# A change to a kernel

A Trainium2 kernel in raw Bass. Each change is traced through the code before it is run; then its result is given, and at the end why.

## The kernel

This version passes the check below. Parts that the changes do not touch are left out, as marked.

~~~python
from contextlib import ExitStack
import concourse.bass as bass
from concourse import mybir
ALU = mybir.AluOpType
ACT = mybir.ActivationFunctionType
F32 = mybir.dt.float32
F16 = mybir.dt.float16
BF16 = mybir.dt.bfloat16
I32 = mybir.dt.int32
X = mybir.AxisListType.X
RMAX = bass.bass_isa.ReduceOp.max
P = 128
# ... lines 13 to 15 left out
A2S = 2.0 ** -9
# ... lines 17 to 19 left out
def build(nc, x, adj, wrow, w1t, b1, gamma, beta, w2t, b2, rw, rb, ew, eb, ow, ob, nw, out):
    N, C, D = x.shape
    DH = w1t.shape[1]
    NE = ew.shape[1]
    CT, KD, KH = C // P, D // P, DH // P
    CG = 2
    assert (C, D, DH, NE) == (512, 256, 512, 4)
    with ExitStack() as ctx:
        def sb(name, shape, dt):
            return ctx.enter_context(nc.sbuf_tensor(name, shape, dt))
# ... lines 30 to 37 stand in the diff
        w2g = sb("w2g", [P, KH, D], F32)
        ewf = sb("ewf", [P, KD, NE * D], F32)
        owf = sb("owf", [P, KD, D], F32)
        rwf = sb("rwf", [P, KD, NE], F32)
        w1h, w1l = sb("w1h", [P, KD, DH], F16), sb("w1l", [P, KD, DH], F16)
        w2h, w2l = sb("w2h", [P, KH, D], F16), sb("w2l", [P, KH, D], F16)
        ewh, ewl = sb("ewh", [P, KD, NE * D], F16), sb("ewl", [P, KD, NE * D], F16)
        owh, owl = sb("owh", [P, KD, D], F16), sb("owl", [P, KD, D], F16)
# ... lines 46 to 53 stand in the diff
        brow = sb("brow", [1, NE * D], F32)
        bwrow = sb("bwrow", [1, D], F32)
        ebias = sb("ebias", [P, NE * D], BF16)
# ... lines 57 to 64 left out
        ksc = sb("ksc", [P, 8], F32)
# ... lines 66 to 70 left out
        tri = sb("tri", [P, CT, NE, NE], F32)
# ... lines 72 to 74 left out
        xin = sb("xin", [P, CT, D], F32)
        adjin = sb("adjin", [P, CT, C], F32)
        h16 = sb("h16", [P, CT, C], F16)
        ht16 = sb("ht16", [P, CT, C], F16)
        wcur = sb("wcur", [P, CT, 3], BF16)
        xbn = sb("xbn", [P, CT, 6], F32)
        xmv = sb("xmv", [P, CT, 2], F32)
# ... lines 82 to 87 stand in the diff
        a1h, a1l = sb("a1h", [P, CT, D], F16), sb("a1l", [P, CT, D], F16)
        a2h, a2l = sb("a2h", [P, KD, C], F16), sb("a2l", [P, KD, C], F16)
# ... lines 90 to 96 left out
        vh, vl = sb("vh", [P, CT, D], F16), sb("vl", [P, CT, D], F16)
        uh, ul = sb("uh", [P, CT, D], F16), sb("ul", [P, CT, D], F16)
        x1 = sb("x1", [P, CT, D], F32)
        ybn = sb("ybn", [P, CT, 6], F32)
        ymv = sb("ymv", [P, CT, 2], F32)
        yve, yrs, ynm, ynb = (sb(n, [P, CT], F32) for n in ("yve", "yrs", "ynm", "ynb"))
        x1k = sb("x1k", [P, CT, D], F32)
        x2 = sb("x2", [P, CT, D], F32)
        x2o = sb("x2o", [P, CT, D], F32)
        xth, xtl = sb("xth", [P, KD, C], F16), sb("xtl", [P, KD, C], F16)
        spare = sb("spare", [P, 1], F32)
        lg = sb("lg", [P, CT, NE], F32)
        ldf, tie, beat = (sb(n, [P, CT, NE, NE], F32) for n in ("ldf", "tie", "beat"))
        rank, lsel, arg, th, wt, mask = (sb(n, [P, CT, NE], F32) for n in ("rank", "lsel", "arg", "th", "wt", "mask"))
        lsum = sb("lsum", [P, CT], F32)
        silu = sb("silu", [P, 4, 512], F32)
        comb = sb("comb", [P, CT, D], F32)
# ... lines 114 to 119 left out
        w_in, c_pool, c_dve, c_act, c_pe = (sem(n) for n in ("w_in", "c_pool", "c_dve", "c_act", "c_pe"))
        x_in, adj_in, out_st = sem("x_in"), sem("adj_in"), sem("out_st")
        ht_rdy, a3_rdy, hnt_rdy = sem("ht_rdy"), sem("a3_rdy"), sem("hnt_rdy")
        a1_rdy, a2_rdy, v_rdy, u_rdy, b3_rdy = (sem(n) for n in ("a1_rdy", "a2_rdy", "v_rdy", "u_rdy", "b3_rdy"))
        xt_rdy, ct_rdy, o_rdy = sem("xt_rdy"), sem("ct_rdy"), sem("o_rdy")
        d_rdy, lg_rdy = sem("d_rdy"), sem("lg_rdy")
        e_rdy = sem("e_rdy")
        ht_cp, a1_hi, relu_dn, hn_dn, hnt_hi, u_hi, x2_dn, sq_dn, xn_dn = (
            sem(n) for n in ("ht_cp", "a1_hi", "relu_dn", "hn_dn", "hnt_hi", "u_hi", "x2_dn", "sq_dn", "xn_dn"))
        a2_hi, v_hi, xt_hi, ct_hi = (sem(n) for n in ("a2_hi", "v_hi", "xt_hi", "ct_hi"))
        xs_hi, th_dn = sem("xs_hi"), sem("th_dn")
        silu_dn = sem("silu_dn")
        h_made, be_max, be_dn, xs_lo, xstat, lg_dn, arg_dn, mask_dn = (
            sem(n) for n in ("h_made", "be_max", "be_dn", "xs_lo", "xstat", "lg_dn", "arg_dn", "mask_dn"))
        d_step = sem("d_step")
        r_step = sem("r_step")
        a1_lo, z_dn, hbn_dn, hstat, hnt_lo, u_lo, x1_dn, ybn_dn, xbn_dn, yf_dn = (
            sem(n) for n in ("a1_lo", "z_dn", "hbn_dn", "hstat", "hnt_lo", "u_lo", "x1_dn", "ybn_dn", "xbn_dn", "yf_dn"))
        ystat = sem("ystat")
        a2_lo, v_lo, xt_lo, ct_lo, y_dn = (sem(n) for n in ("a2_lo", "v_lo", "xt_lo", "ct_lo", "y_dn"))
        comb_st = sem("comb_st")
# ... lines 141 to 147 stand in the diff
            body(eng, 0, True, False, True)
            with eng.Fori(1, N - 1) as g:
# ... lines 150 to 153 left out
        NWEIGHTS = 14
        @block.sync
        def _(sp):
            sp.dma_start(xin[:, :, :], x[0].rearrange("(t p) d -> p t d", p=P)).then_inc(x_in, 16)
            sp.dma_start(adjin[:, :, :], adj[0].rearrange("(t p) e -> p t e", p=P)).then_inc(adj_in, 16)
            for dst, src in (
# ... lines 160 to 162 left out
                (ewf[:, :, :].rearrange("p k (e h) -> p k e h", e=NE), ew.rearrange("(k p) e h -> p k e h", p=P)),
                (owf[:, :, :], ow.rearrange("(k p) h -> p k h", p=P)),
# ... lines 165 to 180 stand in the diff
                        sp.wait_ge(out_rdy, 2 * f + j + 1)
                        sp.dma_start(out[f].rearrange("(t p) d -> p t d", p=P)[:, CG * j:CG * j + CG, :],
                                     outb[:, CG * j:CG * j + CG, :]).then_inc(out_st, 16)
            steps(sp, body, None)
            sp.wait_ge(out_st, 32 * N)
        @block.gpsimd
        def _(gp):
            tt = nc.gpsimd.tensor_tensor
# ... lines 189 to 199 left out
            def root(stat, mv, ve, rs, nm, nb, sem_st, g, per, k, s, stat_per, stat_k):
                gp.wait_ge(stat, stat_per * g + stat_k)
                tt(ve[:, s], mv[:, s, 1], epsln[:, s], ALU.add).then_inc(sem_st, 1)
                tt(nm[:, s], mv[:, s, 0], mone[:, s], ALU.mult).then_inc(sem_st, 1)
                gp.wait_ge(sem_st, per * g + k + 2)
                tt(rs[:, s], ve[:, s], mhalf[:, s], ALU.pow).then_inc(sem_st, 1)
                gp.wait_ge(sem_st, per * g + k + 3)
                tt(nb[:, s], nm[:, s], rs[:, s], ALU.mult).then_inc(sem_st, 1)
            ALL = slice(0, CT)
            def prep_x(g, again=True):
                if again:
# ... lines 211 to 238 stand in the diff
                if ffn:
                    gp.wait_ge(sq_dn, 4 * f + 4)
                    tt(yms[:, :], yss[:, :], invd[:, :], ALU.mult).then_inc(rr_st, 1)
                    gp.wait_ge(rr_st, 3 * f + 1)
                    tt(yme[:, :], yms[:, :], epsrms[:, :], ALU.add).then_inc(rr_st, 1)
# ... lines 244 to 250 stand in the diff
                        gp.wait_ge(yf_dn, 4 * f + CG * j + CG)
                        tt(outb[:, s, :], yf[:, s, :], x1k[:, s, :], ALU.add).then_inc(out_rdy, 1)
                if prep:
                    make_xb(g + 1)
                if ffn:
                    gp.wait_ge(out_st, 32 * f + 32)
            steps(gp, body, None)
# ... lines 258 to 278 stand in the diff
            def hi_rows(dst, src, t, scale, s_hi):
                af(dst, src, ACT.Copy, scale=scale).then_inc(s_hi, 1)
            def expert(act, f, i):
                act.wait_ge(e_rdy, 8 * f + i + 1)
                if i >= 4:
                    act.wait_ge(comb_st, 16 * f + 4 * ((i - 4) // 2) + 4)
                af(silu[:, i % 4, :], bank[E_BANK[i]][:, :], ACT.Silu, scale=ksc[:, 2:3]).then_inc(silu_dn, 1)
# ... lines 286 to 295 left out
            def v_part(act, g, j):
                act.wait_ge(v_rdy, 2 * g + j + 1)
                af(vh[:, CG * j:CG * j + CG, :], bank[V_BANK[j]][:, :].rearrange("p (t d) -> p t d", t=CG),
                   ACT.Copy, scale=VS).then_inc(v_hi, 1)
            def ct_part(act, f, j):
                act.wait_ge(ct_rdy, 2 * f + j + 1)
                af(cth[:, :, 256 * j:256 * j + 256], bank[CT_BANK[j]][:, :].rearrange("p (k c) -> p k c", k=KD),
                   ACT.Copy).then_inc(ct_hi, 1)
            def squares(act, f, j):
                act.wait_ge(y_dn, 2 * f + j + 1)
                for t in range(CG * j, CG * j + CG):
# ... lines 307 to 312 stand in the diff
                    if ffn:
                        act.wait_ge(be_max, g)
                    for k in range(CT):
                        act.wait_ge(ht_rdy, 4 * g + k + 1)
# ... lines 317 to 333 stand in the diff
                        af(xth[:, :, 256 * j:256 * j + 256],
                           bank[XT_BANK[j]][:, :].rearrange("p (k c) -> p k c", k=KD),
                           ACT.Copy, scale=XS).then_inc(xt_hi, 1)
                if conv:
# ... lines 338 to 371 stand in the diff
                if ffn:
                    ct_part(act, f, 0)
                if conv:
                    v_part(act, g, 1)
                if ffn:
                    ct_part(act, f, 1)
                    squares(act, f, 0)
                if conv:
# ... lines 380 to 386 stand in the diff
            steps(act, body, None)
        @block.vector
        def _(dve):
            v = nc.vector
            TT, TS, STT = v.tensor_tensor, v.tensor_scalar, v.scalar_tensor_tensor
            own = sem("dve_setup")
            count = [0]
            def done(ins):
# ... lines 395 to 400 stand in the diff
                    dve.wait_ge(u_rdy, 2 * g)
                TS(h16[:, :, :], adjin[:, :, :], 0.0, None, ALU.not_equal).then_inc(h_made, 1)
            def prep_x_stats(g):
                dve.wait_ge(x_in, 16 * g + 16)
                for t in range(CT):
                    v.bn_stats(xbn[:, t, :], xin[:, t, :]).then_inc(xbn_dn, 1)
# ... lines 407 to 414 left out
            def prep_x_lo(g):
                dve.wait_ge(xs_hi, g + 1)
                STT(xsl[:, :, :], xn[:, :, :], XS, xsh[:, :, :], ALU.mult, ALU.subtract).then_inc(xs_lo, 1)
            prep_h(0, again=False)
            prep_x_stats(0)
            prep_x_aggr(0, again=False)
            done(v.memset(mags[:, :], 0.0))
            done(v.memset(ones[:, :], 1.0))
            done(v.memset(ebias[:, :], 0.0))
            done(v.memset(vbias[:, :], 0.0))
# ... lines 425 to 433 stand in the diff
                if scale != 1.0:
                    done(TS(mags[0:rows, col:col + 1], mags[0:rows, col:col + 1], scale, None, ALU.mult))
            magnitude(0, w1f[:, :, :].rearrange("p k n -> p (k n)"), P, KD * DH, 1.0)
            magnitude(1, w2g[:, :, :].rearrange("p k n -> p (k n)"), P, KH * D, 1.0)
            magnitude(2, ewf[:, :, :].rearrange("p k n -> p (k n)"), P, KD * NE * D, 1.0)
# ... lines 439 to 473 left out
            for i, (full, hi, lo) in enumerate(((w1f, w1h, w1l), (w2g, w2h, w2l), (ewf, ewh, ewl),
                                                (owf, owh, owl), (rwf, rwh, rwl))):
                ins = STT(lo[:, :, :], full[:, :, :], wsc[:, i:i + 1], hi[:, :, :], ALU.mult, ALU.subtract)
                if i < 4:
# ... lines 478 to 494 stand in the diff
            def h_stats(g, t):
                dve.wait_ge(relu_dn, 4 * g + t + 1)
                v.bn_stats(hbn[:, t, :], r[:, t, :]).then_inc(hbn_dn, 1)
            def h_aggr(g, t):
                v.bn_aggr(hmv[:, t, :], hbn[:, t, :]).then_inc(hstat, 1)
            def hnt_part(g, t):
                dve.wait_ge(hnt_hi, 4 * g + t + 1)
                STT(hntl[:, t, :], bank[HNT_BANK[t]][:, :], HS, hnth[:, t, :], ALU.mult, ALU.subtract).then_inc(hnt_lo, 1)
# ... lines 503 to 507 left out
            def ct_part(f, j):
                dve.wait_ge(ct_hi, 2 * f + j + 1)
                s = slice(256 * j, 256 * j + 256)
                TT(ctl[:, :, s], bank[CT_BANK[j]][:, :].rearrange("p (k c) -> p k c", k=KD), cth[:, :, s],
                   ALU.subtract).then_inc(ct_lo, 1)
            def y_part(f, j):
                dve.wait_ge(o_rdy, 2 * f + j + 1)
                if j == 0:
                    dve.wait_ge(x2o_dn, f + 1)
# ... lines 517 to 522 stand in the diff
                    dve.wait_ge(ht_cp, 4 * g + 4)
# ... lines 524 to 546 stand in the diff
                        s = slice(256 * j, 256 * j + 256)
# ... lines 548 to 624 stand in the diff
                    ct_part(f, 1)
                    y_part(f, 0)
                if conv:
# ... lines 628 to 667 stand in the diff
            mm = nc.tensor.matmul
            def three(outp, lh, ll, rh, rl, first, last):
                mm(outp, lh, rh, start=first, stop=False)
                mm(outp, lh, rl, start=False, stop=False)
                return mm(outp, ll, rh, start=False, stop=last)
            pe.wait_ge(w_in, 16 * NWEIGHTS)
            for k in range(KH):
                ins = mm(bank[0][0:1, 0:D], bet[:, k:k + 1], w2f[:, k, :], start=(k == 0), stop=(k == KH - 1))
            ins.then_inc(c_pe, 1)
            def experts(f, t):
                for p in range(2):
                    i = 2 * t + p
                    b = bank[E_BANK[i]][:, :]
                    if i == 2:
                        pe.wait_ge(lg_dn, f + 1)
                    if i >= 3:
                        pe.wait_ge(silu_dn, 8 * f + i - 2)
                    mm(b, ones[:, :], ebias[:, 512 * p:512 * p + 512], start=True, stop=False)
                    for k in range(KD):
                        ins = three(b, xth[:, k, P * t:P * t + P], xtl[:, k, P * t:P * t + P],
                                    ewh[:, k, 512 * p:512 * p + 512], ewl[:, k, 512 * p:512 * p + 512], False, k == KD - 1)
                    ins.then_inc(e_rdy, 1)
# ... lines 690 to 707 left out
            def transposed_comb(f, j):
# ... lines 709 to 711 left out
                for k in range(KD):
                    for t in range(CG):
                        ins = nc.tensor.transpose(bank[CT_BANK[j]][:, 256 * k + P * t:256 * k + P * t + P],
                                                  comb[:, CG * j + t, P * k:P * k + P], ident[:, :])
                ins.then_inc(ct_rdy, 1)
            def out_product(f, j):
                pe.wait_ge(ct_lo, 2 * f + j + 1)
                for t in range(CG * j, CG * j + CG):
                    b = bank[O_BANK[j]][:, D * (t % CG):D * (t % CG) + D]
                    for k in range(KD):
# ... lines 722 to 735 stand in the diff
                    pe.wait_ge(h_made, g + 1)
                    for k in range(CT):
                        if ffn:
# ... lines 739 to 747 stand in the diff
                            ins = nc.tensor.transpose(bank[HT_BANK[k]][:, 0:256].bitcast(F16)[:, P * c:P * c + P],
# ... lines 749 to 756 stand in the diff
                        pe.wait_ge(x1_dn, 4 * g)
                    for t in range(CT):
                        for k in range(CT):
                            ins = mm(bank[D_BANK][:, 4 * t:4 * t + 3], ht16[:, k, P * t:P * t + P], wcur[:, k, :],
                                     start=(k == 0), stop=(k == CT - 1))
                    ins.then_inc(d_rdy, 1)
                if ffn:
                    for j in range(2):
                        pe.wait_ge(x2_dn, 4 * f + CG * j + CG)
                        for k in range(KD):
                            for t in range(CG):
                                ins = nc.tensor.transpose(bank[XT_BANK[j]][:, 256 * k + P * t:256 * k + P * t + P],
# ... lines 769 to 781 stand in the diff
                        for k in range(KD):
                            ins = three(bank[R_BANK][:, NE * t:NE * t + NE], xth[:, k, P * t:P * t + P],
                                        xtl[:, k, P * t:P * t + P], rwh[:, k, :], rwl[:, k, :], k == 0, k == KD - 1)
                    ins.then_inc(lg_rdy, 1)
                    experts(f, 0)
                if conv:
                    pe.wait_ge(a2_lo, 2 * g + 2)
                    for t in range(CT):
                        for k in range(KD):
                            ins = three(bank[A3_BANK[t]][:, :], a2h[:, k, P * t:P * t + P], a2l[:, k, P * t:P * t + P],
# ... lines 792 to 802 stand in the diff
                    transposed_h(g, 3)
                    v_tile(g, 2)
                if ffn:
                    transposed_comb(f, 0)
                if conv:
                    v_tile(g, 3)
                if ffn:
# ... lines 810 to 822 stand in the diff
def kernel(x, adj, L0_gnn_W1, L0_gnn_b1, L0_gnn_gamma, L0_gnn_beta, L0_gnn_W2, L0_gnn_b2, L0_ffn_router_w,
           L0_ffn_router_b, L0_ffn_expert_w, L0_ffn_expert_b, L0_ffn_out_w, L0_ffn_out_b, L0_ffn_norm_w):
# ... lines 825 to 857 left out
~~~

## The check

Each version is built for the chip and then run in the instruction-level simulator with its race detector on. The run must end, and the outputs must be finite and agree with the reference within bounds. A version can fail by a data race, a semaphore race, a deadlock, NaN or inf, wrong values, a read of memory that it has not written, or a refusal by the build. The simulator fills memory that was never written with NaN and refuses most reads of bytes that still belong to an earlier tile. The race detector takes semaphore waits and drains, with what follows from them, as order. Queue order serves between TensorE's matmuls and transposes, except in the row-tile case below; on another engine it does not order a compute instruction's write after an earlier compute instruction's read, whatever the distance. It also counts as data races, when nothing orders them, two engines on one PSUM bank and 32-partition quadrant, reads included; two matmuls from different row tiles of one tiling mode into one bank and quadrant; and two Pool instructions in which different Q7 cores both read or both write the same 16 partitions, the cores being counted from each operand's start partition. A wait on an engine's compute instruction covers its earlier compute instructions. Most reads of SBUF or PSUM bytes last written under another tensor's name are refused, padding included.

## Change 1, to the kernel above

~~~diff
--- before.py
+++ after.py
@@ -30,8 +30,8 @@
         def sem(name):
             return ctx.enter_context(nc.semaphore(name))
         bank = [ctx.enter_context(nc.psum_tensor(f"bank{i}", [P, 512], F32)) for i in range(8)]
-        HT_BANK, A1_BANK, D_BANK, A2_BANK = (0, 2, 3, 1), (0, 2), 4, (3, 1)
-        A3_BANK, HNT_BANK, V_BANK, U_BANK, B3_BANK = (0, 2, 3, 1), (4, 0, 4, 0), (1, 2), (3, 4), (1, 4)
+        HT_BANK, A1_BANK, D_BANK, A2_BANK = (0, 3, 4, 1), (0, 3), 2, (4, 1)
+        A3_BANK, HNT_BANK, V_BANK, U_BANK, B3_BANK = (0, 3, 4, 1), (2, 0, 2, 0), (1, 2), (3, 4), (1, 2)
         XT_BANK, R_BANK, E_BANK, CT_BANK, O_BANK = (5, 6), 7, (5, 6, 7, 5, 6, 7, 5, 6), (7, 5), (6, 7)
         w1f = sb("w1f", [P, KD, DH], F32)
         w2f = sb("w2f", [P, KH, D], F32)
@@ -46,8 +46,7 @@
         rwh, rwl = sb("rwh", [P, KD, NE], F16), sb("rwl", [P, KD, NE], F16)
         gam, bet = sb("gam", [P, KH], F32), sb("bet", [P, KH], F32)
         b1b = sb("b1b", [P, DH], F32)
-        b2b = sb("b2b", [P, CT, D], F32)
-        obb = sb("obb", [P, CT, D], F32)
+        b2b, obb = sb("b2b", [P, D], F32), sb("obb", [P, D], F32)
         nwb = sb("nwb", [P, D], F32)
         rbb = sb("rbb", [P, CT, NE], F32)
         ebrow = sb("ebrow", [1, NE * D], F32)
@@ -82,6 +81,7 @@
         xve, xrs, xnm, xnb = (sb(n, [P, CT], F32) for n in ("xve", "xrs", "xnm", "xnb"))
         xn = sb("xn", [P, CT, D], F32)
         xsh, xsl = sb("xsh", [P, CT, D], F16), sb("xsl", [P, CT, D], F16)
+        xsum = sb("xsum", [P, CT, D], F32)
         xb = sb("xb", [P, CT, D], F32)
         deg, dmax, be = (sb(n, [P, CT], F32) for n in ("deg", "dmax", "be"))
         dsum, dclip, drec, dn, dna, dnb = (sb(n, [P, CT], F32) for n in ("dsum", "dclip", "drec", "dn", "dna", "dnb"))
@@ -141,7 +141,7 @@
         xrs_st, yrs_st = sem("xrs_st"), sem("yrs_st")
         hrs_st = sem("hrs_st")
         rr_st = sem("rr_st")
-        xb_st = sem("xb_st")
+        xs_sum, xb_dn = sem("xs_sum"), sem("xb_dn")
         w_cur, x1_kept, x2o_dn = sem("w_cur"), sem("x1_kept"), sem("x2o_dn")
         out_rdy = sem("out_rdy")
         def steps(eng, body, prep):
@@ -165,16 +165,16 @@
                 (rwf[:, :, :], rw.rearrange("(k p) e -> p k e", p=P)),
                 (ebrow[:, :], eb), (wf[:, :, :], wrow),
                 (b1b[:, :], b1.to_broadcast([P, DH])),
-                (b2b[:, 0, :], b2.to_broadcast([P, D])), (obb[:, 0, :], ob.to_broadcast([P, D])),
+                (b2b[:, :], b2.to_broadcast([P, D])), (obb[:, :], ob.to_broadcast([P, D])),
                 (nwb[:, :], nw.to_broadcast([P, D])), (rbb[:, 0, :], rb.to_broadcast([P, NE])),
             ):
                 sp.dma_start(dst, src).then_inc(w_in, 16)
             def body(sp, g, conv, ffn, prep):
                 if prep:
+                    sp.wait_ge(xs_sum, g + 1)
+                    sp.dma_start(xin[:, :, :], x[g + 1].rearrange("(t p) d -> p t d", p=P)).then_inc(x_in, 16)
                     sp.wait_ge(h_made, g + 1)
                     sp.dma_start(adjin[:, :, :], adj[g + 1].rearrange("(t p) e -> p t e", p=P)).then_inc(adj_in, 16)
-                    sp.wait_ge(xb_st, 2 * g + 2)
-                    sp.dma_start(xin[:, :, :], x[g + 1].rearrange("(t p) d -> p t d", p=P)).then_inc(x_in, 16)
                 if ffn:
                     f = g - 1
                     for j in range(2):
@@ -211,28 +211,32 @@
                     gp.wait_ge(d_rdy, g)
                 root(xstat, xmv, xve, xrs, xnm, xnb, xrs_st, g, 4, 0, ALL, 1, 1)
                 nc.gpsimd.tensor_copy(wcur[:, :, :], wparts[:, g, :, :]).then_inc(w_cur, 1)
-            def make_xb(g, again=True):
+            def sum_x(g, again=True):
                 gp.wait_ge(xn_dn, 4 * g + 4)
                 if again:
+                    gp.wait_ge(xb_dn, g)
+                tt(xsum[:, :, :], xin[:, :, :], xn[:, :, :], ALU.add).then_inc(xs_sum, 1)
+            def make_xb(g, again=True):
+                if again:
                     gp.wait_ge(x1_dn, 4 * g)
-                tt(xb[:, :, :], xin[:, :, :], xn[:, :, :], ALU.add).then_inc(xb_st, 1)
-                gp.wait_ge(xb_st, 2 * g + 1)
-                tt(xb[:, :, :], xb[:, :, :], b2b[:, :, :], ALU.add).then_inc(xb_st, 1)
+                gp.wait_ge(xs_sum, g + 1)
+                tt(xb[:, :, :], xsum[:, :, :], b2b[:, :].unsqueeze(1).to_broadcast([P, CT, D]), ALU.add).then_inc(xb_dn, 1)
             gp.wait_ge(c_dve, 1)
             nc.gpsimd.partition_all_reduce(pmax[:, :], mags[:, :], P, RMAX).then_inc(c_pool, 1)
+            gp.wait_ge(w_in, 16 * NWEIGHTS)
             gp.wait_ge(c_dve, 2)
             prep_x(0, again=False)
+            sum_x(0, again=False)
             make_xb(0, again=False)
             def body(gp, g, conv, ffn, prep):
                 f = g - 1
-                if ffn:
-                    gp.wait_ge(x2_dn, 4 * f + 4)
-                    if not prep:
-                        gp.wait_ge(out_rdy, 2 * f)
-                    tt(x2o[:, :, :], x2[:, :, :], obb[:, :, :], ALU.add).then_inc(x2o_dn, 1)
-                    nc.gpsimd.tensor_copy(x1k[:, :, :], x1[:, :, :]).then_inc(x1_kept, 1)
                 if prep:
                     prep_x(g + 1)
+                if ffn:
+                    gp.wait_ge(x2_dn, 4 * f + 4)
+                    tt(x2o[:, :, :], x2[:, :, :], obb[:, :].unsqueeze(1).to_broadcast([P, CT, D]), ALU.add).then_inc(x2o_dn, 1)
+                if prep:
+                    sum_x(g + 1)
                 if conv:
                     for t in range(CT):
                         root(hstat, hmv, hve, hrs, hnm, hnb, hrs_st, g, 16, 4 * t, slice(t, t + 1), 4, t + 1)
@@ -244,7 +248,8 @@
                     gp.wait_ge(rr_st, 3 * f + 2)
                     tt(yrr[:, :], yme[:, :], mhalf[:, :], ALU.pow).then_inc(rr_st, 1)
                 if conv:
-                    root(ystat, ymv, yve, yrs, ynm, ynb, yrs_st, g, 4, 0, ALL, 1, 1)
+                    for j in range(2):
+                        root(ystat, ymv, yve, yrs, ynm, ynb, yrs_st, g, 8, 4 * j, slice(CG * j, CG * j + CG), 2, j + 1)
                 if ffn:
                     for j in range(2):
                         s = slice(CG * j, CG * j + CG)
@@ -258,21 +263,24 @@
         @block.scalar
         def _(act):
             af = nc.scalar.activation
-            def prep_x(g, again=True):
-                act.wait_ge(xrs_st, 4 * g + 4)
-                if again:
-                    act.wait_ge(xb_st, 2 * g)
-                    act.wait_ge(xs_lo, g)
-                for t in range(CT):
+            def prep_x(g, tiles, again=True):
+                if tiles[0] == 0:
+                    act.wait_ge(xrs_st, 4 * g + 4)
+                    if again:
+                        act.wait_ge(xs_sum, g)
+                        act.wait_ge(xs_lo, g)
+                for t in tiles:
                     af(xn[:, t, :], xin[:, t, :], ACT.Identity, bias=xnb[:, t:t + 1],
                        scale=xrs[:, t:t + 1]).then_inc(xn_dn, 1)
+            def prep_x_hi(g, again=True):
                 act.wait_ge(xn_dn, 4 * g + 4)
                 if again:
                     act.wait_ge(a1_rdy, 2 * g)
                 af(xsh[:, :, :], xn[:, :, :], ACT.Copy, scale=XS).then_inc(xs_hi, 1)
             act.wait_ge(c_pool, 8)
             af(ysq[:, 0:1], epsln[:, 0:1], ACT.Silu).then_inc(c_act, 1)
-            prep_x(0, again=False)
+            prep_x(0, range(CT), again=False)
+            prep_x_hi(0, again=False)
             act.wait_ge(c_dve, 3)
             for i, (full, hi) in enumerate(((w1f, w1h), (w2g, w2h), (ewf, ewh), (owf, owh), (rwf, rwh))):
                 af(hi[:, :, :], full[:, :, :], ACT.Copy, scale=wsc[:, i:i + 1]).then_inc(c_act, 1)
@@ -307,6 +315,16 @@
                     if t > 0:
                         act.wait_ge(sq_dn, 4 * f + t)
                     af(ysq[:, :], y[:, t, :], ACT.Square, accum_out=yss[:, t:t + 1]).then_inc(sq_dn, 1)
+            def a1_part(act, g, j):
+                act.wait_ge(a1_rdy, 2 * g + j + 1)
+                for e in range(CG * j, CG * j + CG):
+                    af(a1h[:, e, :], bank[A1_BANK[j]][:, D * (e % CG):D * (e % CG) + D], ACT.Copy,
+                       scale=be[:, e:e + 1]).then_inc(a1_hi, 1)
+            def x2_part(act, f, j):
+                act.wait_ge(yrs_st, 8 * f + 4 * j + 4)
+                for t in range(CG * j, CG * j + CG):
+                    af(x2[:, t, :], x1[:, t, :], ACT.Identity, bias=ynb[:, t:t + 1],
+                       scale=yrs[:, t:t + 1]).then_inc(x2_dn, 1)
             def body(act, g, conv, ffn, prep):
                 f = g - 1
                 if conv:
@@ -317,17 +335,14 @@
                         af(ht16[:, k, :], bank[HT_BANK[k]][:, 0:256].bitcast(F16), ACT.Copy,
                            accum_out=deg[:, k:k + 1]).then_inc(ht_cp, 1)
                 if ffn:
-                    act.wait_ge(yrs_st, 4 * f + 4)
-                    for t in range(CT):
-                        af(x2[:, t, :], x1[:, t, :], ACT.Identity, bias=ynb[:, t:t + 1],
-                           scale=yrs[:, t:t + 1]).then_inc(x2_dn, 1)
+                    x2_part(act, f, 0)
                 if conv:
                     act.wait_ge(be_dn, g + 1)
-                    for e in range(CT):
-                        if e % CG == 0:
-                            act.wait_ge(a1_rdy, 2 * g + e // CG + 1)
-                        af(a1h[:, e, :], bank[A1_BANK[e // CG]][:, 256 * (e % CG):256 * (e % CG) + 256], ACT.Copy,
-                           scale=be[:, e:e + 1]).then_inc(a1_hi, 1)
+                    a1_part(act, g, 0)
+                if ffn:
+                    x2_part(act, f, 1)
+                if conv:
+                    a1_part(act, g, 1)
                 if ffn:
                     for j in range(2):
                         act.wait_ge(xt_rdy, 2 * f + j + 1)
@@ -338,34 +353,42 @@
                     for k in range(KD):
                         act.wait_ge(a2_rdy, 2 * g + k + 1)
                         af(a2h[:, k, :], bank[A2_BANK[k]][:, :], ACT.Copy, scale=A2S).then_inc(a2_hi, 1)
-                if ffn:
+                if prep:
+                    prep_x(g + 1, range(CT))
+                if ffn:
+                    expert(act, f, 0)
                     act.wait_ge(arg_dn, f + 1)
                     af(th[:, :, :], arg[:, :, :], ACT.Tanh).then_inc(th_dn, 1)
-                    expert(act, f, 0)
                     expert(act, f, 1)
                 if prep:
-                    prep_x(g + 1)
+                    prep_x_hi(g + 1)
                 if conv:
                     relu(act, g, 0)
                     relu(act, g, 1)
                     relu(act, g, 2)
                     norm_h(act, g, 0)
                     relu(act, g, 3)
+                if ffn:
+                    expert(act, f, 2)
+                if conv:
                     norm_h(act, g, 1)
                 if ffn:
-                    expert(act, f, 2)
+                    expert(act, f, 3)
                 if conv:
                     norm_h(act, g, 2)
                 if ffn:
-                    expert(act, f, 3)
+                    expert(act, f, 4)
                 if conv:
                     norm_h(act, g, 3)
                 if ffn:
-                    for i in range(4, 8):
-                        expert(act, f, i)
+                    expert(act, f, 5)
                 if conv:
                     hnt_part(act, g, 0)
                     hnt_part(act, g, 1)
+                if ffn:
+                    expert(act, f, 6)
+                    expert(act, f, 7)
+                if conv:
                     hnt_part(act, g, 2)
                     v_part(act, g, 0)
                     hnt_part(act, g, 3)
@@ -380,7 +403,7 @@
                     for e in range(CT):
                         if e % CG == 0:
                             act.wait_ge(u_rdy, 2 * g + e // CG + 1)
-                        af(uh[:, e, :], bank[U_BANK[e // CG]][:, 256 * (e % CG):256 * (e % CG) + 256], ACT.Copy,
+                        af(uh[:, e, :], bank[U_BANK[e // CG]][:, D * (e % CG):D * (e % CG) + D], ACT.Copy,
                            scale=be[:, e:e + 1]).then_inc(u_hi, 1)
                 if ffn:
                     squares(act, f, 1)
@@ -395,6 +418,8 @@
                 count[0] += 1
                 ins.then_inc(own, 1)
                 dve.wait_ge(own, count[0])
+            def flat(t):
+                return t[:, :, :, :].rearrange("p t e j -> p (t e j)")
             def prep_h(g, again=True):
                 dve.wait_ge(adj_in, 16 * g + 16)
                 if again:
@@ -425,9 +450,8 @@
             dve.wait_ge(w_in, 16 * NWEIGHTS)
             for k in range(KH):
                 done(TS(w2g[:, k, :], w2f[:, k, :], gam[:, k:k + 1], None, ALU.mult))
-            for dst in (b2b, obb, rbb):
-                for t in range(1, CT):
-                    done(v.tensor_copy(dst[:, t, :], dst[:, 0, :]))
+            for t in range(1, CT):
+                done(v.tensor_copy(rbb[:, t, :], rbb[:, 0, :]))
             def magnitude(col, src, rows, n, scale):
                 done(STT(absbuf[0:rows, 0:n], src, -1.0, src, ALU.mult, ALU.max))
                 done(v.reduce_max(mags[0:rows, col:col + 1], absbuf[0:rows, 0:n], X))
@@ -478,17 +502,16 @@
                     done(ins)
             ins.then_inc(c_dve, 1)
             prep_x_lo(0)
-            def combine(f, t):
-                for e in range(NE):
-                    src = silu[:, (2 * t + e // 2) % 4, D * (e % 2):D * (e % 2) + D]
-                    m = mask[:, t, e:e + 1]
-                    if e % 2 == 0:
-                        dve.wait_ge(silu_dn, 8 * f + 2 * t + e // 2 + 1)
-                    if e == 0:
-                        TS(comb[:, t, :], src, m, None, ALU.mult).then_inc(comb_st, 1)
-                    else:
-                        dve.wait_ge(comb_st, 16 * f + 4 * t + e)
-                        STT(comb[:, t, :], src, m, comb[:, t, :], ALU.mult, ALU.add).then_inc(comb_st, 1)
+            def combine(f, t, e):
+                src = silu[:, (2 * t + e // 2) % 4, D * (e % 2):D * (e % 2) + D]
+                m = mask[:, t, e:e + 1]
+                if e % 2 == 0:
+                    dve.wait_ge(silu_dn, 8 * f + 2 * t + e // 2 + 1)
+                if e == 0:
+                    TS(comb[:, t, :], src, m, None, ALU.mult).then_inc(comb_st, 1)
+                else:
+                    dve.wait_ge(comb_st, 16 * f + 4 * t + e)
+                    STT(comb[:, t, :], src, m, comb[:, t, :], ALU.mult, ALU.add).then_inc(comb_st, 1)
             def z_part(g, t):
                 dve.wait_ge(a3_rdy, 4 * g + t + 1)
                 STT(z[:, t, :], bank[A3_BANK[t]][:, :], dna[:, t:t + 1], b1b[:, :], ALU.mult, ALU.add).then_inc(z_dn, 1)
@@ -517,6 +540,50 @@
                 s = slice(CG * j, CG * j + CG)
                 STT(y[:, s, :], bank[O_BANK[j]][:, :].rearrange("p (t d) -> p t d", t=CG), ksc[:, 3:4], x2o[:, s, :],
                     ALU.mult, ALU.add).then_inc(y_dn, 1)
+            def a1_part(g, j):
+                dve.wait_ge(a1_hi, 4 * g + CG * j + CG)
+                for e in range(CG * j, CG * j + CG):
+                    STT(a1l[:, e, :], bank[A1_BANK[j]][:, D * (e % CG):D * (e % CG) + D], be[:, e:e + 1], a1h[:, e, :],
+                        ALU.mult, ALU.subtract).then_inc(a1_lo, 1)
+            def d_vector(g):
+                dve.wait_ge(d_rdy, g + 1)
+                v.reduce_sum(dsum[:, :], bank[D_BANK][:, 0:CT * 4].rearrange("p (t w) -> p t w", w=4)[:, :, 0:3],
+                             X).then_inc(d_step, 1)
+                dve.wait_ge(d_step, 6 * g + 1)
+                TS(dclip[:, :], dsum[:, :], 1.2e-38, None, ALU.max).then_inc(d_step, 1)
+                dve.wait_ge(d_step, 6 * g + 2)
+                v.reciprocal(drec[:, :], dclip[:, :]).then_inc(d_step, 1)
+                dve.wait_ge(d_step, 6 * g + 3)
+                STT(dn[:, :], dsum[:, :], 0.0, drec[:, :], ALU.is_gt, ALU.mult).then_inc(d_step, 1)
+                dve.wait_ge(d_step, 6 * g + 4)
+                TS(dna[:, :], dn[:, :], ksc[:, 0:1], None, ALU.mult).then_inc(d_step, 1)
+                TS(dnb[:, :], dn[:, :], ksc[:, 1:2], None, ALU.mult).then_inc(d_step, 1)
+            def route(f):
+                dve.wait_ge(lg_rdy, f + 1)
+                STT(lg[:, :, :], bank[R_BANK][:, 0:CT * NE].rearrange("p (t e) -> p t e", e=NE), ksc[:, 4:5],
+                    rbb[:, :, :], ALU.mult, ALU.add).then_inc(lg_dn, 1)
+                dve.wait_ge(lg_dn, f + 1)
+                TT(ldf[:, :, :, :], lg[:, :, :].unsqueeze(2).to_broadcast([P, CT, NE, NE]),
+                   lg[:, :, :].unsqueeze(3).to_broadcast([P, CT, NE, NE]), ALU.subtract).then_inc(r_step, 1)
+                dve.wait_ge(r_step, 8 * f + 1)
+                STT(flat(tie), flat(ldf), 0.0, flat(tri), ALU.is_ge, ALU.mult).then_inc(r_step, 1)
+                dve.wait_ge(r_step, 8 * f + 2)
+                STT(flat(beat), flat(ldf), 0.0, flat(tie), ALU.is_gt, ALU.max).then_inc(r_step, 1)
+                dve.wait_ge(r_step, 8 * f + 3)
+                v.reduce_sum(rank[:, :, :], beat[:, :, :, :], X).then_inc(r_step, 1)
+                dve.wait_ge(r_step, 8 * f + 4)
+                STT(lsel[:, :, :], rank[:, :, :], 1.5, lg[:, :, :], ALU.is_lt, ALU.mult).then_inc(r_step, 1)
+                dve.wait_ge(r_step, 8 * f + 5)
+                v.reduce_sum(lsum[:, :], lsel[:, :, :], X).then_inc(r_step, 1)
+                dve.wait_ge(r_step, 8 * f + 6)
+                STT(arg[:, :, :], lsum[:, :].unsqueeze(2).to_broadcast([P, CT, NE]), -0.5, lg[:, :, :],
+                    ALU.mult, ALU.add).then_inc(arg_dn, 1)
+            def make_mask(f):
+                dve.wait_ge(th_dn, f + 1)
+                TS(wt[:, :, :], th[:, :, :], ksc[:, 5:6], ksc[:, 6:7], ALU.mult, ALU.add).then_inc(r_step, 1)
+                dve.wait_ge(r_step, 8 * f + 7)
+                STT(mask[:, :, :], rank[:, :, :], 1.5, wt[:, :, :], ALU.is_lt, ALU.mult).then_inc(r_step, 1)
+                dve.wait_ge(r_step, 8 * f + 8)
             def body(dve, g, conv, ffn, prep):
                 f = g - 1
                 if conv:
@@ -524,23 +591,9 @@
                     TS(dmax[:, :], deg[:, :], 1.0, None, ALU.max).then_inc(be_max, 1)
                     dve.wait_ge(be_max, g + 1)
                     v.reciprocal(be[:, :], dmax[:, :]).then_inc(be_dn, 1)
-                    for e in range(CT):
-                        if e % CG == 0:
-                            dve.wait_ge(a1_hi, 4 * g + e + CG)
-                        STT(a1l[:, e, :], bank[A1_BANK[e // CG]][:, 256 * (e % CG):256 * (e % CG) + 256],
-                            be[:, e:e + 1], a1h[:, e, :], ALU.mult, ALU.subtract).then_inc(a1_lo, 1)
-                    dve.wait_ge(d_rdy, g + 1)
-                    v.reduce_sum(dsum[:, :], bank[D_BANK][:, 0:CT * 4].rearrange("p (t w) -> p t w", w=4)[:, :, 0:3],
-                                 X).then_inc(d_step, 1)
-                    dve.wait_ge(d_step, 6 * g + 1)
-                    TS(dclip[:, :], dsum[:, :], 1.2e-38, None, ALU.max).then_inc(d_step, 1)
-                    dve.wait_ge(d_step, 6 * g + 2)
-                    v.reciprocal(drec[:, :], dclip[:, :]).then_inc(d_step, 1)
-                    dve.wait_ge(d_step, 6 * g + 3)
-                    STT(dn[:, :], dsum[:, :], 0.0, drec[:, :], ALU.is_gt, ALU.mult).then_inc(d_step, 1)
-                    dve.wait_ge(d_step, 6 * g + 4)
-                    TS(dna[:, :], dn[:, :], ksc[:, 0:1], None, ALU.mult).then_inc(d_step, 1)
-                    TS(dnb[:, :], dn[:, :], ksc[:, 1:2], None, ALU.mult).then_inc(d_step, 1)
+                    a1_part(g, 0)
+                if conv:
+                    a1_part(g, 1)
                 if ffn:
                     for j in range(2):
                         dve.wait_ge(xt_hi, 2 * f + j + 1)
@@ -548,77 +601,78 @@
                         STT(xtl[:, :, s], bank[XT_BANK[j]][:, :].rearrange("p (k c) -> p k c", k=KD), XS,
                             xth[:, :, s], ALU.mult, ALU.subtract).then_inc(xt_lo, 1)
                 if conv:
-                    for k in range(KD):
-                        dve.wait_ge(a2_hi, 2 * g + k + 1)
-                        STT(a2l[:, k, :], bank[A2_BANK[k]][:, :], A2S, a2h[:, k, :], ALU.mult,
-                            ALU.subtract).then_inc(a2_lo, 1)
+                    d_vector(g)
                 if prep:
                     prep_x_stats(g + 1)
-                if ffn:
-                    dve.wait_ge(lg_rdy, f + 1)
-                    STT(lg[:, :, :], bank[R_BANK][:, 0:CT * NE].rearrange("p (t e) -> p t e", e=NE), ksc[:, 4:5],
-                        rbb[:, :, :], ALU.mult, ALU.add).then_inc(lg_dn, 1)
-                    dve.wait_ge(lg_dn, f + 1)
-                    TT(ldf[:, :, :, :], lg[:, :, :].unsqueeze(2).to_broadcast([P, CT, NE, NE]),
-                       lg[:, :, :].unsqueeze(3).to_broadcast([P, CT, NE, NE]), ALU.subtract).then_inc(r_step, 1)
+                if conv:
+                    dve.wait_ge(a2_hi, 2 * g + 1)
+                    STT(a2l[:, 0, :], bank[A2_BANK[0]][:, :], A2S, a2h[:, 0, :], ALU.mult,
+                        ALU.subtract).then_inc(a2_lo, 1)
                 if prep:
                     prep_x_aggr(g + 1)
-                if ffn:
-                    flat = (lambda t: t[:, :, :, :].rearrange("p t e j -> p (t e j)"))
-                    dve.wait_ge(r_step, 8 * f + 1)
-                    STT(flat(tie), flat(ldf), 0.0, flat(tri), ALU.is_ge, ALU.mult).then_inc(r_step, 1)
-                    dve.wait_ge(r_step, 8 * f + 2)
-                    STT(flat(beat), flat(ldf), 0.0, flat(tie), ALU.is_gt, ALU.max).then_inc(r_step, 1)
-                    dve.wait_ge(r_step, 8 * f + 3)
-                    v.reduce_sum(rank[:, :, :], beat[:, :, :, :], X).then_inc(r_step, 1)
-                    dve.wait_ge(r_step, 8 * f + 4)
-                    STT(lsel[:, :, :], rank[:, :, :], 1.5, lg[:, :, :], ALU.is_lt, ALU.mult).then_inc(r_step, 1)
-                    dve.wait_ge(r_step, 8 * f + 5)
-                    v.reduce_sum(lsum[:, :], lsel[:, :, :], X).then_inc(r_step, 1)
-                    dve.wait_ge(r_step, 8 * f + 6)
-                    STT(arg[:, :, :], lsum[:, :].unsqueeze(2).to_broadcast([P, CT, NE]), -0.5, lg[:, :, :],
-                        ALU.mult, ALU.add).then_inc(arg_dn, 1)
-                    dve.wait_ge(th_dn, f + 1)
-                    TS(wt[:, :, :], th[:, :, :], ksc[:, 5:6], ksc[:, 6:7], ALU.mult, ALU.add).then_inc(r_step, 1)
-                    dve.wait_ge(r_step, 8 * f + 7)
-                    STT(mask[:, :, :], rank[:, :, :], 1.5, wt[:, :, :], ALU.is_lt, ALU.mult).then_inc(r_step, 1)
-                    dve.wait_ge(r_step, 8 * f + 8)
-                    combine(f, 0)
-                if prep:
-                    prep_x_lo(g + 1)
+                if conv:
+                    dve.wait_ge(a2_hi, 2 * g + 2)
+                    STT(a2l[:, 1, :], bank[A2_BANK[1]][:, :], A2S, a2h[:, 1, :], ALU.mult,
+                        ALU.subtract).then_inc(a2_lo, 1)
+                if ffn:
+                    route(f)
+                    make_mask(f)
+                    combine(f, 0, 0)
+                    combine(f, 0, 1)
                 if conv:
                     dve.wait_ge(d_step, 6 * g + 6)
                     z_part(g, 0)
+                if ffn:
+                    combine(f, 0, 2)
+                if conv:
                     z_part(g, 1)
+                if ffn:
+                    combine(f, 0, 3)
+                if conv:
                     h_stats(g, 0)
+                    dve.wait_ge(hbn_dn, 4 * g + 1)
                     z_part(g, 2)
+                    h_aggr(g, 0)
                     h_stats(g, 1)
-                    dve.wait_ge(hbn_dn, 4 * g + 1)
+                    dve.wait_ge(hbn_dn, 4 * g + 2)
                     z_part(g, 3)
-                    h_aggr(g, 0)
-                    dve.wait_ge(hbn_dn, 4 * g + 2)
+                    h_aggr(g, 1)
                     h_stats(g, 2)
-                    h_aggr(g, 1)
+                if ffn:
+                    combine(f, 1, 0)
+                    combine(f, 1, 1)
+                if conv:
                     dve.wait_ge(hbn_dn, 4 * g + 3)
                     h_stats(g, 3)
                     h_aggr(g, 2)
                     dve.wait_ge(hbn_dn, 4 * g + 4)
                     v.memset(spare[:, :], 0.0)
-                if ffn:
-                    combine(f, 1)
-                if conv:
                     h_aggr(g, 3)
                 if ffn:
-                    combine(f, 2)
-                    combine(f, 3)
+                    combine(f, 1, 2)
+                    combine(f, 1, 3)
+                    combine(f, 2, 0)
+                    combine(f, 2, 1)
+                    combine(f, 2, 2)
+                    combine(f, 2, 3)
                 if conv:
                     hnt_part(g, 0)
+                if ffn:
+                    combine(f, 3, 0)
+                    combine(f, 3, 1)
+                if conv:
                     hnt_part(g, 1)
+                if ffn:
+                    combine(f, 3, 2)
+                    combine(f, 3, 3)
+                if conv:
                     hnt_part(g, 2)
                     v_part(g, 0)
                     hnt_part(g, 3)
                 if ffn:
                     ct_part(f, 0)
+                if prep:
+                    prep_x_lo(g + 1)
                 if conv:
                     v_part(g, 1)
                 if ffn:
@@ -628,40 +682,36 @@
                     for e in range(CT):
                         if e % CG == 0:
                             dve.wait_ge(u_hi, 4 * g + e + CG)
-                        STT(ul[:, e, :], bank[U_BANK[e // CG]][:, 256 * (e % CG):256 * (e % CG) + 256],
+                        STT(ul[:, e, :], bank[U_BANK[e // CG]][:, D * (e % CG):D * (e % CG) + D],
                             be[:, e:e + 1], uh[:, e, :], ALU.mult, ALU.subtract).then_inc(u_lo, 1)
                 if ffn:
                     y_part(f, 1)
+                    if not prep:
+                        dve.wait_ge(out_rdy, 2 * f)
+                    v.tensor_copy(x1k[:, :, :], x1[:, :, :]).then_inc(x1_kept, 1)
                 if prep:
                     prep_h(g + 1)
                 if conv:
-                    dve.wait_ge(xb_st, 2 * g + 2)
+                    dve.wait_ge(xb_dn, g + 1)
                     if ffn:
                         dve.wait_ge(x1_kept, f + 1)
                     for j in range(2):
                         dve.wait_ge(b3_rdy, 2 * g + j + 1)
                         for t in range(CG * j, CG * j + CG):
-                            STT(x1[:, t, :], bank[B3_BANK[j]][:, 256 * (t % CG):256 * (t % CG) + 256],
+                            STT(x1[:, t, :], bank[B3_BANK[j]][:, D * (t % CG):D * (t % CG) + D],
                                 dnb[:, t:t + 1], xb[:, t, :], ALU.mult, ALU.add).then_inc(x1_dn, 1)
                         for t in range(CG * j, CG * j + CG):
                             dve.wait_ge(x1_dn, 4 * g + t + 1)
                             v.bn_stats(ybn[:, t, :], x1[:, t, :]).then_inc(ybn_dn, 1)
+                        dve.wait_ge(ybn_dn, 4 * g + CG * j + CG)
+                        v.memset(spare[:, :], 0.0)
+                        for t in range(CG * j, CG * j + CG):
+                            ins = v.bn_aggr(ymv[:, t, :], ybn[:, t, :])
+                        ins.then_inc(ystat, 1)
                 if ffn:
                     dve.wait_ge(rr_st, 3 * f + 3)
                     for t in range(CT):
-                        if t == 1 and conv:
-                            dve.wait_ge(ybn_dn, 4 * g + 4)
                         STT(yf[:, t, :], y[:, t, :], yrr[:, t:t + 1], nwb[:, :], ALU.mult, ALU.mult).then_inc(yf_dn, 1)
-                        if t == 1 and conv:
-                            for a in range(CT):
-                                ins = v.bn_aggr(ymv[:, a, :], ybn[:, a, :])
-                            ins.then_inc(ystat, 1)
-                elif conv:
-                    dve.wait_ge(ybn_dn, 4 * g + 4)
-                    v.memset(spare[:, :], 0.0)
-                    for a in range(CT):
-                        ins = v.bn_aggr(ymv[:, a, :], ybn[:, a, :])
-                    ins.then_inc(ystat, 1)
             steps(dve, body, None)
         @block.tensor
         def _(pe):
@@ -722,14 +772,21 @@
                         ins = three(b, cth[:, k, P * t:P * t + P], ctl[:, k, P * t:P * t + P], owh[:, k, :], owl[:, k, :],
                                     k == 0, k == KD - 1)
                 ins.then_inc(o_rdy, 1)
-            def incidence(g, banks, weights, hi, lo, s_rdy):
-                for e in range(CT):
+            def incidence(g, banks, weights, hi, lo, s_lo, per, s_rdy):
+                def part(e, ks):
                     b = bank[banks[e // CG]][:, D * (e % CG):D * (e % CG) + D]
-                    for k in range(CT):
+                    for k in ks:
                         mm(b, weights[:, k, P * e:P * e + P], hi[:, k, :], start=(k == 0), stop=False)
                         ins = mm(b, weights[:, k, P * e:P * e + P], lo[:, k, :], start=False, stop=(k == CT - 1))
-                    if e % CG == CG - 1:
-                        ins.then_inc(s_rdy, 1)
+                    return ins
+                pe.wait_ge(s_lo, per * g + per // 2)
+                part(0, (0, 1))
+                part(CG, (0, 1))
+                pe.wait_ge(s_lo, per * g + per)
+                part(0, (2, 3))
+                part(1, range(CT)).then_inc(s_rdy, 1)
+                part(CG, (2, 3))
+                part(CG + 1, range(CT)).then_inc(s_rdy, 1)
             def body(pe, g, conv, ffn, prep):
                 f = g - 1
                 if conv:
@@ -739,9 +796,9 @@
                             if k == 0:
                                 pe.wait_ge(hnt_lo, 4 * g)
                             elif k == 1:
-                                pe.wait_ge(v_lo, 2 * g)
+                                pe.wait_ge(u_lo, 4 * (g - 1) + 2)
                             elif k == 2:
-                                pe.wait_ge(u_lo, 4 * (g - 1) + 2)
+                                pe.wait_ge(u_lo, 4 * g)
                             else:
                                 pe.wait_ge(x1_dn, 4 * (g - 1) + 2)
                         for c in range(CT):
@@ -749,8 +806,15 @@
                                                       h16[:, c, P * k:P * k + P], ident16[:, :])
                         ins.then_inc(ht_rdy, 1)
                     pe.wait_ge(xs_lo, g + 1)
-                    pe.wait_ge(ht_cp, 4 * g + 2)
-                    incidence(g, A1_BANK, h16, xsh, xsl, a1_rdy)
+                    for e in range(CT):
+                        if e % CG == 0:
+                            pe.wait_ge(ht_cp, 4 * g + e // CG + 1)
+                        b = bank[A1_BANK[e // CG]][:, D * (e % CG):D * (e % CG) + D]
+                        for k in range(CT):
+                            mm(b, h16[:, k, P * e:P * e + P], xsh[:, k, :], start=(k == 0), stop=False)
+                            ins = mm(b, h16[:, k, P * e:P * e + P], xsl[:, k, :], start=False, stop=(k == CT - 1))
+                        if e % CG == CG - 1:
+                            ins.then_inc(a1_rdy, 1)
                     pe.wait_ge(ht_cp, 4 * g + 4)
                     pe.wait_ge(w_cur, g + 1)
                     if ffn:
@@ -769,13 +833,18 @@
                                                           x2[:, CG * j + t, P * k:P * k + P], ident[:, :])
                         ins.then_inc(xt_rdy, 1)
                 if conv:
-                    pe.wait_ge(a1_lo, 4 * g + 4)
-                    for d in range(KD):
-                        for k in range(CT):
-                            mm(bank[A2_BANK[d]][:, :], a1h[:, k, P * d:P * d + P], ht16[:, k, :], start=(k == 0), stop=False)
-                            ins = mm(bank[A2_BANK[d]][:, :], a1l[:, k, P * d:P * d + P], ht16[:, k, :], start=False,
-                                     stop=(k == CT - 1))
-                        ins.then_inc(a2_rdy, 1)
+                    for half in range(2):
+                        pe.wait_ge(a1_lo, 4 * g + CG * half + CG)
+                        for d in range(KD):
+                            if half == 0:
+                                pe.wait_ge(ht_cp, 4 * g + 3 + d)
+                            for k in range(CG * half, CG * half + CG):
+                                mm(bank[A2_BANK[d]][:, :], a1h[:, k, P * d:P * d + P], ht16[:, k, :],
+                                   start=(k == 0), stop=False)
+                                ins = mm(bank[A2_BANK[d]][:, :], a1l[:, k, P * d:P * d + P], ht16[:, k, :],
+                                         start=False, stop=(k == CT - 1))
+                            if half == 1:
+                                ins.then_inc(a2_rdy, 1)
                 if ffn:
                     pe.wait_ge(xt_lo, 2 * f + 2)
                     for t in range(CT):
@@ -792,11 +861,14 @@
                                         w1h[:, k, :], w1l[:, k, :], k == 0, k == KD - 1)
                         ins.then_inc(a3_rdy, 1)
                 if ffn:
-                    for t in range(1, CT):
-                        experts(f, t)
+                    experts(f, 1)
+                    experts(f, 2)
                 if conv:
                     transposed_h(g, 0)
                     transposed_h(g, 1)
+                if ffn:
+                    experts(f, 3)
+                if conv:
                     v_tile(g, 0)
                     transposed_h(g, 2)
                     v_tile(g, 1)
@@ -810,13 +882,11 @@
                     transposed_comb(f, 1)
                     out_product(f, 0)
                 if conv:
-                    pe.wait_ge(v_lo, 2 * g + 2)
-                    incidence(g, U_BANK, h16, vh, vl, u_rdy)
+                    incidence(g, U_BANK, h16, vh, vl, v_lo, 2, u_rdy)
                 if ffn:
                     out_product(f, 1)
                 if conv:
-                    pe.wait_ge(u_lo, 4 * g + 4)
-                    incidence(g, B3_BANK, ht16, uh, ul, b3_rdy)
+                    incidence(g, B3_BANK, ht16, uh, ul, u_lo, 4, b3_rdy)
             pe.wait_ge(c_pool, 11)
             pe.wait_ge(c_dve, 4)
             steps(pe, body, None)
~~~

### Trace

1. Hunks in order.
 - HT, A1, D, A2, A3, HNT and B3 banks are renumbered over banks 0-4.
 - `b2b`, `obb` shrink to [P, D]; `xsum` [P, CT, D] appears.
 - `xb_st` splits into `xs_sum`, `xb_dn`.
 - SP loads xin after `xs_sum`, before adjin.
 - Pool: `sum_x`/`make_xb` split, `prep_x` first, early `w_in` wait, `ystat` root in two halves.
 - ACT: `prep_x` split from `prep_x_hi`; `a1_part`, `x2_part`; experts interleaved with h work.
 - DVE: `combine` per expert, helpers, moved order, x1k copy taken from Pool, ymv in halves.
 - PE: HT waits, per-bank A1 waits, A2 in halves, `incidence` in parts, `experts(f, 3)` moved.

2. Space. Per partition b2b and obb each go from 4096 to 1024 bytes, and xsum adds 4096: net minus 2048. No space risk.

3. Banks at the start of a step. HT uses 0, 3, 4, 1.
 - Bank 0 was last HNT[3]; `pe.wait_ge(hnt_lo, 4 * g)` covers it.
 - Bank 3 was U[0]; `u_lo, 4 * (g - 1) + 2` means e=0,1 are read.
 - Bank 4 was U[1]; `u_lo, 4 * g`.
 - Bank 1 was B3[0]; `x1_dn, 4 * (g - 1) + 2`.
 - D bank 2 was B3[1]; `x1_dn, 4 * g`.
 At g=0 there is no previous step; set-up use precedes `c_dve, 4`. All five match.

4. A1 uses 0 and 3. `ht_cp, 4 * g + e // CG + 1` gives 4g+1 for HT[0]=0 and 4g+2 for HT[1]=3. A2 uses 4 and 1: `4 * g + 3 + d` gives HT[2] and HT[3]. A3 (0, 3, 4, 1) follows `a2_lo, 2 * g + 2`, and A2 itself waited for a1_lo up to 4g+4, so the readers of banks 0 and 3 are finished too.

5. HNT (2, 0, 2, 0) now shares bank 2 with D and with V[1]. Does HNT[0] meet the D read? norm_h(0) depends on hstat, which DVE raises after z_part, itself behind `d_step, 6 * g + 6`; the read is over. Does v_tile(g, 2) overwrite HNT[2] in bank 2? The v_tile lines are left out. But hntl[:, t, :] is the transpose of token tile t, so v_tile(2) must have hntl tile 2 before it multiplies, and that tile is finished only at hnt_lo 4g+3, after both engines read bank 2. The close is likely a wait on `hnt_lo` at the head of v_tile, before its first matmul into bank 2. V[0]=1 follows A3[3], read by z_part(3), ahead of every hnt_lo on DVE.

6. Accumulation in `incidence`. Per the Trainium skill's PSUM page, a first matmul clears bits across its whole bank on the quadrants it writes, so here two open groups in one bank, each with its own start, would break. Order: part(0, 0-1) in bank A, part(2, 0-1) in bank B, part(0, 2-3) finishes A's left half, part(1) opens A's right half, part(2, 2-3) finishes B's left, part(3) opens B's right. Never two open in one bank. A2 has one group per bank across halves. Safe.

7. Partial waits. U: `per // 2` = 1, so v_lo 2g+1 gives vh, vl tiles 0,1, exactly k=0,1. B3: u_lo 4g+2 gives uh, ul tiles 0,1. B3 banks 1 and 2 were V; U's second wait, v_lo 2g+2, already covers both. U banks 3 and 4 held A3, read before hnt. A2 half 0 reads a1 tiles 0,1 behind a1_lo 4g+2. Counts agree.

8. The x chain. xin for g+1 is loaded after `xs_sum, g + 1`, that is sum_x(g), which waited xn_dn 4g+4; ACT's and DVE's xin reads come before. Can ACT overwrite xn early? prep_x(g+1) waits `xs_sum, g+1` and `xs_lo, g+1`; the latter follows xs_hi of g, so the ACT read of xn is covered as well. xsh is guarded by `a1_rdy, 2 * g`. xsum rewrite waits `xb_dn, g`; xb rewrite waits `x1_dn, 4 * g`. `b2b` and `obb` on Pool are plain SBUF broadcasts, DMA-written before `w_in`, which Pool now waits for.

9. ystat halves. DVE raises ystat twice a step; Pool waits 2g+1 and 2g+2. yrs_st rises 8 a step: internal waits 8g+2, 8g+3, then 8g+6, 8g+7; ACT waits 8f+4 and 8f+8. The two `v.memset(spare` in the j loop: the second follows x1_dn and ybn_dn waits raised by later DVE instructions, so the first is covered. bn_aggr reads ybn after `ybn_dn, 4 * g + CG * j + CG`.

10. x1k moved to DVE. Who still reads x1k? Pool's outb of f-1. Without prep, `out_rdy, 2 * f` orders it. With prep there is no direct wait. But DVE's hnt_part in the same step depends on ACT hnt, PE transpose, norm_h and hrs_st; that Pool root comes after last step's outb, and a wait on an engine's compute instruction covers its earlier compute instructions. Ordered. x1 is overwritten after `x1_kept, f + 1`. Pool's outb waits yf_dn, raised after the copy on DVE, so the new data is ordered too. x2 rewriting by ACT waits yrs_st, later on Pool than the x2o read.

11. Deadlock, middle step. ACT prep_x needs xrs_st, first on Pool, which needs xstat; DVE reaches prep_x_aggr after a2_hi 2g+1 and xt_hi, which ACT issues earlier. Pool sum_x needs xn_dn, already issued. expert 0, then tanh: DVE route needs only lg_rdy. combine(0,0),(0,1) need silu 1, z0 needs A3, combine(0,2) needs expert 1; then relu 0. z2 follows h_stats(0), which needs relu 0 only; norm_h(0) follows h_aggr(0). combine(1,0) needs expert 2, behind relu 3, which needs z3 after h_stats(1): available.

12. Later half. norm_h(1), expert 3, norm_h(2), expert 4 (comb_st 16f+4 reached), norm_h(3), expert 5. PE issues experts 1 and 2, needing silu up to 8f+3, before transposing h. hnt0, hnt1, then experts 6 and 7: PE's i=6 needs silu 8f+4, i=7 8f+5, both earlier; comb_st 16f+8 comes before DVE's hnt_part(0). DVE's hnt_part(1) follows combine(3,0), needing expert 6, which ACT issues after hnt1. No cycle. prep_x_lo only needs xs_hi, long issued.

13. Counts and last trips. combine stays in (t, e) order, so comb_st 16f+4t+e holds; d_step 6 and r_step 8 a step are unchanged. At g=N only ffn parts run, out_rdy 2(N-1) has come from the step before, and yf waits rr_st 3f+3 as issued. hbn waits precede each h_aggr.

14. Weighing. No fault was met. The riskiest changes are bank 2 shared by D, HNT and V[1], and the x1k write on prep steps; the hnt_lo dependency and the hrs_st chain through hnt_part close them. Unseen waits in v_tile and transposed_h leave a little doubt. The forecast is that it passes.

Verdict before the run: it passes the check (chance of passing: 84 in 100).

### Result

The version passed the check.

## Why change 1 passed

A near version deadlocked:

~~~text
DeadlockException: Deadlock detected!
simulate(): machine quiescent with 49 timeline(s) still parked — deadlock:
  core 0 I-118: parked on SemWait { wait: SyncWait { sync_type: semaphore, id: 174, ant_name: Some("out_rdy"), wait_mode: sem_ge_imm, wait_value: Some(31), wait_reg: None }, receive_overhead_ns: 0 }
  core 0 I-1612: parked on SemWait { wait: SyncWait { sync_type: semaphore, id: 164, ant_name: Some("comb_st"), wait_mode: sem_ge_imm, wait_value: Some(247), wait_reg: None }, receive_overhead_ns: 7 }
[cut]
~~~

From that version to this one:

~~~diff
--- before.py
+++ after.py
@@ -647,10 +647,8 @@
                     h_aggr(g, 2)
                     dve.wait_ge(hbn_dn, 4 * g + 4)
-                    if ffn:
-                        combine(f, 1, 2)
-                    else:
-                        v.memset(spare[:, :], 0.0)
+                    v.memset(spare[:, :], 0.0)
                     h_aggr(g, 3)
                 if ffn:
+                    combine(f, 1, 2)
                     combine(f, 1, 3)
                     combine(f, 2, 0)
~~~

The weak place is the last step, where the `ffn` parts run and the `conv` parts do not. `combine` raises `comb_st` once per call, and each call with e above 0 waits for `16 * f + 4 * t + e`, so all sixteen calls must run in every `ffn` step. This version keeps `combine(f, 1, 2)` under `if ffn:`, and the filler before `h_aggr(g, 3)` is an unconditional `v.memset(spare[:, :], 0.0)`.

The near version put that call inside the `if conv:` block. In steps with both flags nothing is lost. In the last step it is skipped, `comb_st` stops at 16f+6, and `combine(f, 1, 3)` waits for 16f+7. The message fits: `comb_st` 247 is 16·15+4+3, so f=15, t=1, e=3. The call with e=2 would have raised 246 to 247. `out_rdy` 31 is 2·15+0+1, the SP store wait of the same f. That I-1612 is this Vector wait and I-118 the SP one is likely; the message names only semaphores and values. f=15 as the last step is inferred, since N is not printed.

The deciding rule comes from the code: its wait constants and its nesting. Lines giving the last step its flags are left out; the deadlock agrees with `conv` false.

On a chip. No chip run of this version is shown, and a pass in the simulator leaves that open.

The trace in hindsight. The forecast was right. Step 13 decided it: it took the last trip, said "only ffn parts run", and held `comb_st` at 16f+4t+e. It argued from the order of the calls without listing that all sixteen stand outside `if conv:`, the property the near version broke; recounted, they do. Step 13's last-step flags rest on left-out lines. Step 5 rests on an unseen `v_tile`, steps 5 and 10 also on an unseen `norm_h`, and step 3's set-up remark on unseen set-up lines. The pass settles these doubts for the simulator only.

To carry over. When a semaphore-counted call is moved between `if conv:` and `if ffn:` blocks, recount its increments for the step in which only one flag is set, against the constants of the waits that follow.
